# A change to a kernel

A Trainium2 kernel in raw Bass. Each change is traced through the code before it is run; then its result is given, and at the end why.

## The inputs

From the reference program:

~~~python
kernel_name = 'mk_hybrid_d1_jaxref_r8_9f1d19'
~~~

The reference program's inputs, by name, type and shape:

~~~text
L0_attn_a_x: float32 [4, 512, 256]
L0_attn_a_Wq: float32 [256, 256]
L0_attn_a_bq: float32 [256]
L0_attn_a_Wk: float32 [256, 256]
L0_attn_a_bk: float32 [256]
L0_attn_a_Wv: float32 [256, 256]
L0_attn_a_bv: float32 [256]
L0_attn_a_Wo: float32 [256, 256]
L0_attn_a_bo: float32 [256]
L0_attn_b_Wv: float32 [256, 256]
L0_attn_b_Wg: float32 [256, 256]
L0_attn_b_bg: float32 [256]
L0_attn_b_Wq: float32 [256, 256]
L0_attn_b_bq: float32 [256]
L0_attn_b_Wo: float32 [256, 256]
L0_ffn_W1: float32 [1024, 256]
L0_ffn_W2: float32 [256, 1024]
L0_ffn_W3: float32 [1024, 256]
~~~

## The kernel

This version passes the check below. Parts that the changes do not touch are left out, as marked.

~~~python
from contextlib import ExitStack
import concourse.bass as bass
from concourse import mybir
F32 = mybir.dt.float32
F32R = mybir.dt.float32r
ALU = mybir.AluOpType
ACT = mybir.ActivationFunctionType
AX = mybir.AxisListType
P = 128
BATCH, SEQ, D = 4, 512, 256
HEADS, HD = 16, 16
HID = 1024
TT = SEQ // P
KD = D // P
GROUPS = 4
GH = HEADS // GROUPS
PAIRS = HEADS // 2
FT = HID // P
STEPS = PAIRS * TT
# ... lines 20 to 29 left out
HALF = 64
# ... lines 31 to 33 left out
DMA = 16
# ... lines 35 to 38 left out
QDMAS = 6 * DMA
def build(nc, x, wq, wk, wv, wo, bqk_d, bv, bo, mv_, mg, mq, bgq_d, mo, w1, w2, w3, ident_d, had_d, out):
    ctx = ExitStack()
    with ctx:
        def sb(name, shape, dt=F32):
            return ctx.enter_context(nc.sbuf_tensor(name, shape, dt))
        def sem(name):
            return ctx.enter_context(nc.semaphore(name))
        X = sb("X", [P, BATCH * TT, D])
        XNs = sb("XNs", [P, TT, D])
        xf = sb("xf", [P, KD, SEQ])
        xTh = sb("xTh", [P, 2, KD, SEQ], F32R)
        xTl = sb("xTl", [P, 2, KD, SEQ], F32R)
        ring = sb("ring", [P, 2, 2, PAIRS, SEQ], F32R)
        PR = sb("PR", [P, 8, SEQ])
        Vp = sb("Vp", [P, TT, HEADS, 2 * HD])
        vst = sb("vst", [P, TT, D])
        qf = sb("qf", [P, 2, SEQ])
        qh = sb("qh", [P, 2, SEQ], F32R)
        ql = sb("ql", [P, 2, SEQ], F32R)
        OT = sb("OT", [P, SEQ // 32, 32])
        OTn = sb("OTn", [P, SEQ // 32, 32])
        AOf = sb("AOf", [P, SEQ])
        AOh = sb("AOh", [P, 4, SEQ], F32R)
        AOl = sb("AOl", [P, 4, SEQ], F32R)
        WAh = sb("WAh", [P, 3, KD, D], F32R)
        WAl = sb("WAl", [P, 3, KD, D], F32R)
        WOh = sb("WOh", [P, 2, D], F32R)
        WOl = sb("WOl", [P, 2, D], F32R)
        W2h = sb("W2h", [P, FT, D], F32R)
        W2l = sb("W2l", [P, FT, D], F32R)
        bqk = sb("bqk", [P, 4])
        bgq = sb("bgq", [P, 4])
        bvt = sb("bvt", [P, D])
        bot = sb("bot", [P, D])
        ident = sb("ident", [P, P])
        had = sb("had", [P, P])
        mxr = sb("mxr", [P, 2, 2, 2 * TT])
        ms = sb("ms", [P, 2, 2, 2 * TT])
        mT = sb("mT", [32, P])
        rec = sb("rec", [P, SEQ // 32])
# ... lines 80 to 82 left out
        rstd = sb("rstd", [P, BATCH * TT])
        eps = sb("eps", [P, BATCH * TT])
        mhalf = sb("mhalf", [P, BATCH * TT])
        decay = sb("decay", [P, 1])
# ... lines 87 to 92 stand in the diff
        def parts(slot):
            v = ring[:, :, :, :, :].rearrange("p u q a n -> p (u q a n)")
            n = KD * HID
            return v[:, 2 * slot * n:(2 * slot + 1) * n], v[:, (2 * slot + 1) * n:(2 * slot + 2) * n]
        def quarter(slot, i):
            return tuple(v[:, i * SEQ:(i + 1) * SEQ] for v in parts(slot))
        x_in = [sem(f"x_in{b}") for b in range(BATCH)]
        wqk_in, wv_in, wo_in, bias_in, ident_in, const_in, w2_in, ones_in = (
# ... lines 101 to 108 stand in the diff
        qk_ready, qk_f, qk_hi, qk_lo, v_ready, v_copied, vp_ready, bo_added = (
            sem(n) for n in ("qk_ready", "qk_f", "qk_hi", "qk_lo", "v_ready", "v_copied", "vp_ready", "bo_added"))
        ring_in = [sem(f"ring_in{n}") for n in range(4)]
        s1_ready, max_done, mh_done, ml_done, mps_ready, mt_ready, mrow_in = (
            sem(n) for n in ("s1_ready", "max_done", "mh_done", "ml_done", "mps_ready", "mt_ready", "mrow_in"))
        st_ready, exp_done, av_done, ot_done, rec_done, otn_done, aof_ready, aoh_done, aol_done, wo_ready, x_done = (
            sem(n) for n in ("st_ready", "exp_done", "av_done", "ot_done", "rec_done", "otn_done", "aof_ready",
                             "aoh_done", "aol_done", "wo_ready", "x_done"))
        scr_w = [sem(f"scr_w{g}") for g in range(3)]
        w_in = [sem(f"w_in{g}") for g in range(3)]
        lhi_done, llo_done, mem_hi, mem_lo = (sem(n) for n in ("lhi_done", "llo_done", "mem_hi", "mem_lo"))
        g_ready, u_ready, sg_done, hf_done, hh_done, hl_done, y_ready = (
            sem(n) for n in ("g_ready", "u_ready", "sg_done", "hf_done", "hh_done", "hl_done", "y_ready"))
        bg_ready, bq_ready, bv_ready, bsg_done, bsq_done, bst2_done, scan_done, load_done, lh_done, ll_done = (
            sem(n) for n in ("bg_ready", "bq_ready", "bv_ready", "bsg_done", "bsq_done", "bst2_done", "scan_done",
                             "load_done", "lh_done", "ll_done"))
        out_done = sem("out_done")
        def rows(qk, n_part, blk):
            return [slice(HALF * blk + i, HALF * blk + KROWS, 3) for i, p in enumerate(ROW_OF[qk]) if p == n_part]
        def by_half(v, raw):
# ... lines 129 to 165 stand in the diff
                for blk in range(2):
                    r = HALF * blk + MROW
                    sp.dma_start(ring[r:r + 2, b % 2, QI, 2 * g:2 * g + 2, :].bitcast(F32),
                                 mT[16 * blk:16 * blk + 16, :]).then_inc(mrow_in, DMA)
            def weights_in(w):
                sp.wait_ge(scr_w[w], (4 if w == W_MEM else 1) * DMA)
                sp.dma_start(parts(w)[1].bitcast(F32), wscr[w, :, :]).then_inc(w_in[w], DMA)
            def layout(w, j, k, src):
# ... lines 174 to 193 stand in the diff
                    if b == BATCH - 1 and s == 0:
                        sp.wait_ge(st_ready, 2 * STEPS * b)
                        weights_in(W_UP)
                        weights_in(W_LIN)
                    if s % 8 == MAX_AT:
                        S = (STEPS * b + s + LEAD) // 8 - 1
                        if S < LAST_GROUP:
                            max_rows(S)
                    if b < BATCH - 1:
                        for n in range(4):
                            if s == QK_AT[n] + 2:
                                ring_load(b + 1, n)
            sp.wait_ge(st_ready, 2 * STEPS * BATCH)
            weights_in(W_MEM)
            ov = out.rearrange("b (t p) d -> b p t d", p=P)
            for c in range(BATCH):
                sp.wait_ge(x_done, 2 * (3 * BATCH + c + 1))
                sp.dma_start(ov[c, :, :, :], X[:, c * TT:(c + 1) * TT, :]).then_inc(out_done, DMA)
            sp.wait_ge(out_done, DMA * BATCH)
        @block.tensor
        def _(pe):
            def mm(dst, lhsT, rhs, start, stop):
                return nc.tensor.matmul(dst, lhsT, rhs, start=start, stop=stop, skip_group_check=True)
            def split_mm(dst, pairs, start=True, stop=True):
                n = 3 * len(pairs)
                ops = [(l, r) for ll, lh, rl, rh in pairs for l, r in ((ll, rh), (lh, rl), (lh, rh))]
                for i, (l, r) in enumerate(ops):
                    last = mm(dst, l, r, start and i == 0, stop and i == n - 1)
                return last
            def ln_transpose(dt, bank):
                for t in range(TT):
                    last = nc.tensor.transpose(bank[:, t * P:(t + 1) * P], XNs[:, t, dt * P:(dt + 1) * P], ident[:, :])
                last.then_inc(lnT_ready, 1)
            def xt(par, kt):
                return xTl[:, par, kt, :], xTh[:, par, kt, :]
            def project_qk(b, n, part, bank=MB):
                w, m = n % 2, n // 2 * P
                ops = [(1, 1, 0), (1, 1, 1), (0, 1, 0), (0, 1, 1), (0, 0, 0), (0, 0, 1)]
                for i in part:
                    lo, r, kt = ops[i]
                    if i == 4:
                        pe.wait_ge(x_lo, 2 * (b + 1))
                    lhsT = (WAl if lo else WAh)[:, w, kt, m:m + P]
                    last = mm(bank, lhsT, xt(0, kt)[r], i == 0, i == 5)
                if 5 in part:
                    last.then_inc(qk_ready, 1)
            def project_v(b, half, part, bank=MB):
                ops = [(t, kt, l, w) for t in range(2) for kt in range(KD) for l, w in ((0, WAh), (1, WAl), (1, WAh))]
                for i in range(6 * part, 6 * part + 6):
                    t, kt, l, w = ops[i]
                    tok = (2 * half + t) * P
                    last = mm(bank[:, t * D:(t + 1) * D], xt(0, kt)[l][:, tok:tok + P], w[:, 2, kt, :],
                              i % 6 == 0, i % 6 == 5)
                if part == 1:
                    last.then_inc(v_ready, 1)
            def out_projection(half, part, bank=MB):
                for t in range(2):
                    ts = slice((2 * half + t) * P, (2 * half + t + 1) * P)
                    last = split_mm(bank[:, t * D:(t + 1) * D],
                                    [(AOl[:, 2 + part, ts], AOh[:, 2 + part, ts], WOl[:, part, :], WOh[:, part, :])],
                                    part == 0 and t == 0, part == 1)
                if part == 1:
                    last.then_inc(wo_ready, 1)
            def score_qk(U, h):
                b, p, t = U // STEPS, U % STEPS // TT, U % TT
                i, blk = 2 * U + h, 1 - h
                r = HALF * blk
                mm(PS[:, QK0 + i % 3, :], ring[r:r + KROWS, b % 2, QI, p, t * P:(t + 1) * P],
                   ring[r:r + KROWS, b % 2, KI, p, :], True, True).then_inc(s1_ready, 1)
            def score_kq(K, h):
# ... lines 264 to 266 left out
                mm(PS[:, KQ0 + j % 3, :], ring[r:r + MROW + 2, b % 2, KI, p, kt * P:(kt + 1) * P],
                   ring[r:r + MROW + 2, b % 2, QI, p, :], True, True).then_inc(st_ready, 1)
            def wait_qk(U, h):
                if U % 16 == 0 and h == 0:
                    b, mt = U // STEPS, U % STEPS // 16
                    pe.wait_ge(ring_in[2 * mt], QDMAS * (b + 1))
                    pe.wait_ge(ring_in[2 * mt + 1], QDMAS * (b + 1))
                if 2 * U + h >= 3:
                    pe.wait_ge(max_done, 2 * U + h - 2)
# ... lines 276 to 282 left out
            def weigh_values(a):
# ... lines 284 to 287 left out
                    pe.wait_ge(vp_ready, S + 1)
                    if S:
                        pe.wait_ge(ot_done, S)
                for j in range(GH):
# ... lines 292 to 297 stand in the diff
                ln_transpose(dt, PS[:, dt, :])
# ... lines 299 to 325 stand in the diff
                    wait_kq(K, h)
                    if K + LEAD < STEPS * BATCH:
                        wait_qk(K + LEAD, h)
                    score_kq(K, h)
# ... lines 330 to 332 left out
                        weigh_values((K - 3) // 2)
                for dt in range(KD):
                    if s == LN_AT[dt]:
                        pe.wait_ge(xns_ready, b + 2)
# ... lines 337 to 352 stand in the diff
                            pe.wait_ge(v_copied, 2 * (b + 2))
                        nc.tensor.transpose(MB[0:32, 0:P], ms[:, :, :, :].rearrange("p a b k -> p (a b k)"),
                                            ident[:, :]).then_inc(mps_ready, 1)
                if b < BATCH - 1:
                    for n in range(4):
                        if s == QK_AT[n]:
                            if n == 0:
                                pe.wait_ge(x_hi, 2 * (b + 2))
                                pe.wait_ge(mt_ready, (K + LEAD) // 8)
# ... lines 362 to 368 stand in the diff
                    for half in range(2):
                        if s == V_AT[half]:
                            if half == 0:
                                pe.wait_ge(mt_ready, (K + LEAD - 1) // 8)
                            else:
                                pe.wait_ge(v_copied, 2 * (b + 1) + 1)
                        if s in (V_AT[half], V_AT[half] + 1):
                            project_v(b + 1, half, s - V_AT[half])
                if b:
                    for half in range(2):
                        if s == OUT_AT[half]:
# ... lines 380 to 386 stand in the diff
                                pe.wait_ge(x_done, 2 * b - 1)
                        if s in (OUT_AT[half], OUT_AT[half] + 1):
                            out_projection(half, s - OUT_AT[half])
            weigh_values(STEPS * BATCH // 2 - 1)
            def attention_out():
                pe.wait_ge(aol_done, 2 * BATCH)
                for half in range(2):
                    for part in range(2):
                        out_projection(half, part, PS[:, 6 + half, :])
            def ffn_chunk(n, f0, par, last, left=None, left_at=0):
                w1h, w1l = (v.rearrange("p (k n) -> p k n", k=KD) for v in parts(W_UP))
                w3h, w3l = (v.rearrange("p (k n) -> p k n", k=KD) for v in parts(W_LIN))
                def down(f):
                    if f == 0:
                        pe.wait_ge(x_done, 2 * (n + BATCH) - 2 * (n == 0))
                    pe.wait_ge(hl_done, FT * f0 + f + 1)
                    for t in range(TT):
                        ts = slice(t * P, (t + 1) * P)
                        last_ = split_mm(PS[:, 4 + t // 2, t % 2 * D:(t % 2 + 1) * D],
                                         [(AOl[:, f % 4, ts], AOh[:, f % 4, ts], W2l[:, f, :], W2h[:, f, :])],
                                         f == 0 and t % 2 == 0, f == FT - 1)
                        if f == FT - 1 and t % 2:
                            last_.then_inc(y_ready, 1)
                pe.wait_ge(x_lo, 2 * (n + BATCH + 1))
                for f in range(FT):
                    fs = slice(f * P, (f + 1) * P)
                    if FT * f0 + f >= 2:
                        pe.wait_ge(hf_done, FT * f0 + f - 1)
                    for bank, wl, wh, ready in ((f % 2, w1l, w1h, g_ready), (2 + f % 2, w3l, w3h, u_ready)):
                        split_mm(PS[:, bank, :], [(wl[:, k, fs], wh[:, k, fs]) + xt(par, k) for k in range(KD)])\
                            .then_inc(ready, 1)
# ... lines 418 to 429 left out
            def memory_phase():
                wh, wl = (v.rearrange("p (w k n) -> p w k n", w=4, k=KD) for v in parts(W_MEM))
                tiles = ((1, bg_ready), (0, bv_ready), (2, bq_ready))
                def products(par, m, w, x_lo_part, x_hi_part, ready=None):
                    ms_ = slice(m * P, (m + 1) * P)
                    ops = [(wt[:, w, k, ms_], xTh[:, par, k, :]) for k in range(KD) for wt in (wl, wh)] * x_hi_part
                    ops += [(wh[:, w, k, ms_], xTl[:, par, k, :]) for k in range(KD)] * x_lo_part
                    for i, (l, r) in enumerate(ops):
                        last = mm(PS[:, 3 * m + w, :], l, r, i == 0 and x_hi_part, i == len(ops) - 1 and x_lo_part)
                    if ready:
                        last.then_inc(ready, 1)
                def load_out(c, m):
                    pe.wait_ge(ll_done, KD * c + m + 1)
                    for t in range(TT):
                        ts = slice(t * P, (t + 1) * P)
                        last = split_mm(PS[:, 6 + t // 2, t % 2 * D:(t % 2 + 1) * D],
                                        [(AOl[:, m, ts], AOh[:, m, ts], wl[:, 3, m, :], wh[:, 3, m, :])],
                                        m == 0 and t % 2 == 0, m == KD - 1)
                        if m == KD - 1 and t % 2:
                            last.then_inc(y_ready, 1)
                pe.wait_ge(x_lo, 2 * (2 * BATCH + 1))
                for w, ready in tiles:
                    products(0, 0, w, True, True, ready)
                pe.wait_ge(x_done, 4 * BATCH)
                for c in range(BATCH):
                    n = BATCH + c
                    for w, ready in tiles:
                        if w == 2:
                            pe.wait_ge(xns_ready, n + BATCH + 2)
# ... lines 459 to 465 stand in the diff
                        for w, _ in tiles:
                            products(1 - c % 2, 0, w, False, True)
                        load_out(c, 1)
                        pe.wait_ge(x_lo, 2 * (n + BATCH + 2))
                        for w, ready in tiles:
# ... lines 471 to 477 stand in the diff
            pe.wait_ge(mem_lo, 4)
            last_load_out = memory_phase()
            for c in range(BATCH):
                ffn_chunk(2 * BATCH + c, BATCH + c, c % 2, c == BATCH - 1, last_load_out if c == 0 else None)
        @block.scalar
        def _(act):
            def hi(dst, src, scale=1.0):
                return nc.scalar.activation(dst, src, ACT.Copy, scale=scale)
            def ln_evacuate(L, dt, bank):
                act.wait_ge(lnT_ready, 2 * L + dt + 1)
# ... lines 488 to 501 stand in the diff
                act.wait_ge(v_ready, 2 * b + half + 1)
                if b:
                    act.wait_ge(vp_ready, 4 * b)
                hi(vst[:, 2 * half:2 * half + 2, :].rearrange("p t n -> p (t n)"), bank).then_inc(v_copied, 1)
            def max_evacuate(S):
                act.wait_ge(mps_ready, S + 1)
                if S:
                    act.wait_ge(mrow_in, 2 * DMA * S)
                hi(mT[:, :], MB[0:32, 0:P]).then_inc(mt_ready, 1)
            act.dma_start(qf[:, 0, :].rearrange("p (k n) -> p k n", k=KD),
                          wq.rearrange("(k p) n -> p k n", p=P)).then_inc(wqk_in, DMA)
            act.dma_start(qf[:, 1, :].rearrange("p (k n) -> p k n", k=KD),
                          wk.rearrange("(k p) n -> p k n", p=P)).then_inc(wqk_in, DMA)
            act.dma_start(xf[:, 0, :].rearrange("p (k n) -> p k n", k=KD),
                          wv.rearrange("(k p) n -> p k n", p=P)).then_inc(wv_in, DMA)
            for blk in range(2):
                act.dma_start(bqk[HALF * blk:HALF * blk + HALF, :], bqk_d.rearrange("(k b) c -> b k c", b=2)[blk, :, :])\
                    .then_inc(bias_in, DMA)
            act.wait_ge(wqk_in, 2 * DMA)
            for i in range(2):
                hi(by_half(WAh[:, i, :, :], False), by_half(qf[:, i, :], True)).then_inc(whi_done, 1)
            act.wait_ge(wv_in, DMA)
            hi(WAh[:, 2, :, :].rearrange("p k n -> p (k n)"), xf[:, 0, :]).then_inc(whi_done, 1)
            act.wait_ge(wlo_done, 3)
            for dt in range(KD):
                act.wait_ge(lnT_ready, dt + 1)
# ... lines 528 to 548 stand in the diff
                for blk in range(2):
                    j = 2 * K + blk
# ... lines 551 to 558 stand in the diff
                    if s == LN_AT[dt]:
                        ln_evacuate(b + 1, dt, MB)
                    if s == LN_AT[dt] + 1:
                        ln_hi(b + 1, dt, 0)
                if s % 8 == MAX_AT and (K + LEAD) // 8 - 1 < LAST_GROUP:
                    max_evacuate((K + LEAD) // 8 - 1)
                if s == 6 and b:
                    act.wait_ge(aof_ready, 2 * b)
                    hi(AOh[:, 3, :], AOf[:, :]).then_inc(aoh_done, 1)
                if s == 22:
# ... lines 569 to 571 left out
                    hi(AOh[:, 2, :], AOf[:, :]).then_inc(aoh_done, 1)
                if b < BATCH - 1:
# ... lines 574 to 578 left out
                    for half in range(2):
                        if s == V_AT[half] + 1:
                            v_evacuate(b + 1, half)
            act.wait_ge(aof_ready, 2 * BATCH)
            hi(AOh[:, 3, :], AOf[:, :]).then_inc(aoh_done, 1)
            def ffn_chunk(n, f0, par, last):
                for f in range(FT):
                    act.wait_ge(g_ready, FT * f0 + f + 1)
                    nc.scalar.activation(PR[:, f % 2, :], PS[:, f % 2, :], ACT.Silu).then_inc(sg_done, 1)
                    act.wait_ge(hf_done, FT * f0 + f + 1)
                    if n == 0 and f == 2:
                        act.wait_ge(wo_ready, 2 * BATCH)
                    hi(AOh[:, f % 4, :], PR[:, 2 + f % 2, :]).then_inc(hh_done, 1)
# ... lines 592 to 595 left out
            def mem_chunk(n, par):
                c0 = n - BATCH
                def sigmoid(dst, bank, bias, ready, m, done):
                    act.wait_ge(ready, KD * c0 + m + 1)
                    nc.scalar.activation(dst, bank, ACT.Sigmoid, bias=bias).then_inc(done, 1)
# ... lines 601 to 604 left out
                def load_hi(m):
                    act.wait_ge(load_done, KD * c0 + m + 1)
                    hi(AOh[:, m, :], PR[:, 4 + m, :]).then_inc(lh_done, 1)
# ... lines 608 to 625 left out
        def _(dve):
# ... lines 627 to 630 left out
            def moments(n0, count, n):
                dve.wait_ge(bst_done, n)
                pause()
                for t in range(count):
                    last = nc.vector.bn_aggr(mom[:, n0 + t, :], bst[:, n0 + t, :])
                last.then_inc(mom_done, 1)
            def statistics(X0, n0, count, n):
                for t in range(count):
                    last = tile_statistics(X0 + t, n0 + t)
                last.then_inc(bst_done, 1)
                moments(n0, count, n)
# ... lines 642 to 644 left out
            def normalise(X0, n0, L):
                if L:
                    dve.wait_ge(lnT_ready, 2 * L)
                for t in range(TT):
                    last = normalise_tile(X0 + t, n0 + t, t)
                last.then_inc(xns_ready, 1)
            def lo(dst, src, h):
                return nc.vector.tensor_tensor(dst, src, h.bitcast(F32), ALU.subtract)
            def row_max(U):
                S, p, t = U // 8, U // TT % 2, U % TT
                for h in range(2):
                    i, blk = 2 * U + h, 1 - h
                    dve.wait_ge(s1_ready, i + 1)
                    if U % 8 == 0 and h == 0 and S >= 2:
                        dve.wait_ge(ml_done, S - 1)
                    nc.vector.tensor_reduce(mxr[:, S % 2, blk, TT * p + t:TT * p + t + 1], PS[:, QK0 + i % 3, :], AX.X,
                                            ALU.max, negate=True).then_inc(max_done, 1)
            nc.vector.memset(AOf[:, :], 1.0).then_inc(one_done, 1)
            nc.vector.memset(OTn[:, :, :], 0.0).then_inc(zero_done, 1)
            nc.vector.memset(decay[:, :], DECAY)
            dve.wait_ge(x_in[0], DMA)
            statistics(0, 0, TT, 1)
            for i in range(3):
                if i == 2:
                    dve.wait_ge(rstd_done, 1)
                    normalise(0, 0, 0)
                dve.wait_ge(whi_done, i + 1)
                if i == 2:
                    lo(WAl[:, i, :, :].rearrange("p k n -> p (k n)"), xf[:, 0, :],
                       WAh[:, i, :, :].rearrange("p k n -> p (k n)")).then_inc(wlo_done, 1)
                else:
                    lo(by_half(WAl[:, i, :, :], False), by_half(qf[:, i, :], True), by_half(WAh[:, i, :, :], False))\
                        .then_inc(wlo_done, 1)
# ... lines 678 to 706 stand in the diff
                    dve.wait_ge(otn_done, S)
                else:
                    dve.wait_ge(wol_done, 1)
                nc.vector.transpose(OT[:, :, :].rearrange("p a c -> p (a c)"), OB).then_inc(ot_done, 1)
# ... lines 711 to 713 left out
            def transpose_back(S):
# ... lines 715 to 717 left out
                nc.vector.transpose(AOf[:, :], OTn[:, :, :].rearrange("p a c -> p (a c)")).then_inc(aof_ready, 1)
            def add_attention(b, half, bank=MB):
                dve.wait_ge(wo_ready, 2 * b + half + 1)
                dve.wait_ge(bo_added, b + 1)
                v = X[:, TT * b + 2 * half:TT * b + 2 * half + 2, :].rearrange("p t n -> p (t n)")
                nc.vector.tensor_tensor(v, v, bank, ALU.add).then_inc(x_done, 1)
# ... lines 724 to 728 left out
            for K in range(STEPS * BATCH):
# ... lines 730 to 732 left out
                S = K // 8 - 1
# ... lines 734 to 740 left out
                            dve.wait_ge(ones_in, 4 * DMA)
                        transpose_back(S)
                if b:
                    if s == OUT_AT[0] + 1:
# ... lines 745 to 752 stand in the diff
                    t = s - STAT_AT
                    if t == 0:
                        dve.wait_ge(x_done, 2)
                    done = tile_statistics(t, t)
# ... lines 757 to 760 left out
                if b < BATCH - 1 and NORM_AT <= s < NORM_AT + 4:
                    t, c = s - NORM_AT, (b + 2) % BATCH
                    if t == 0:
                        dve.wait_ge(rstd_done, (3, 4, 5)[b])
# ... lines 765 to 770 left out
            S = LAST_GROUP - 1
# ... lines 772 to 776 left out
            def ffn_chunk(n, f0, c4, X0, last, split_mem=False, prepared=False):
                for f in range(FT):
                    dve.wait_ge(u_ready, FT * f0 + f + 1)
                    dve.wait_ge(sg_done, FT * f0 + f + 1)
                    nc.vector.tensor_tensor(PR[:, 2 + f % 2, :], PR[:, f % 2, :], PS[:, 2 + f % 2, :], ALU.mult)\
                        .then_inc(hf_done, 1)
                    dve.wait_ge(hh_done, FT * f0 + f + 1)
                    lo(AOl[:, f % 4, :], PR[:, 2 + f % 2, :], AOh[:, f % 4, :]).then_inc(hl_done, 1)
# ... lines 785 to 791 left out
                    if f == 3 and not last:
                        dve.wait_ge(rstd_done, n + 6)
# ... lines 794 to 841 left out
        def _(pool):
            def reciprocal_deviation(n0, count, n):
# ... lines 844 to 847 left out
                nc.gpsimd.tensor_tensor(rstd[:, n0:n0 + count], veps[:, n0:n0 + count], mhalf[:, n0:n0 + count], ALU.pow)\
                    .then_inc(rstd_done, 1)
            def lo(dst, src, h):
                return nc.gpsimd.tensor_tensor(dst, src, h.bitcast(F32), ALU.subtract)
            def x_lo_part(L, dt, par):
                pool.wait_ge(x_hi, 2 * L + dt + 1)
                lo(xTl[:, par, dt, :], xf[:, dt, :], xTh[:, par, dt, :]).then_inc(x_lo, 1)
            def qk_lo_part(b, n):
                pool.wait_ge(qk_hi, 4 * b + n + 1)
                lo(ql[:, n % 2, :], qf[:, n % 2, :], qh[:, n % 2, :]).then_inc(qk_lo, 1)
            def split_max(S):
                pool.wait_ge(max_done, 16 * (S + 1))
                if S:
                    pool.wait_ge(mps_ready, S)
                m = mxr[:, S % 2, :, :]
                nc.gpsimd.tensor_copy(ms[:, :, 0, :].bitcast(F32R), m).then_inc(mh_done, 1)
                pool.wait_ge(mh_done, S + 1)
                nc.gpsimd.tensor_tensor(ms[:, :, 1, :].bitcast(F32R), m, ms[:, :, 0, :], ALU.subtract).then_inc(ml_done, 1)
            def place_values(b, g):
                pool.wait_ge(v_copied, 2 * b + 2)
# ... lines 868 to 870 left out
                nc.gpsimd.tensor_tensor(Vp[:, :, GH * g:GH * (g + 1), 0:HD],
                                        vst[:, :, cs].rearrange("p t (h c) -> p t h c", c=HD),
                                        bvt[:, cs].rearrange("p (h c) -> p h c", c=HD).unsqueeze(1)
                                        .broadcast_to([P, TT, GH, HD]), ALU.add).then_inc(vp_ready, 1)
            def divide(S):
# ... lines 876 to 879 left out
                nc.gpsimd.tensor_tensor(OTn[:, :, c:c + HD], OT[:, :, 0:HD],
                                        rec[:, :].unsqueeze(2).broadcast_to([P, SEQ // 32, HD]), ALU.mult)\
                    .then_inc(otn_done, 1)
            def output_lo(n):
                pool.wait_ge(aoh_done, n)
                lo(AOl[:, 2 + (n - 1) % 2, :], AOf[:, :], AOh[:, 2 + (n - 1) % 2, :]).then_inc(aol_done, 1)
            def add_bo(b):
                pool.wait_ge(xns_ready, b + 1)
                v = X[:, TT * b:TT * (b + 1), :]
                nc.gpsimd.tensor_tensor(v, v, bot[:, :].unsqueeze(1).broadcast_to([P, TT, D]), ALU.add).then_inc(bo_added, 1)
            nc.gpsimd.memset(mhalf[:, :], -0.5)
            nc.gpsimd.memset(eps[:, :], EPS).then_inc(pool_init, 1)
            nc.gpsimd.memset(Vp[:, :, :, HD:HD + 1], 1.0).then_inc(pool_init, 1)
# ... lines 893 to 899 stand in the diff
                            .rearrange("p (m u r) -> p m u r", u=2, r=r * D) for h in (st % 2, 1 - st % 2))
                if st:
                    pool.wait_ge(fly_done, st)
# ... lines 903 to 919 stand in the diff
                for dt in range(KD):
                    if s == LN_AT[dt] + 1:
                        x_lo_part(b + 1, dt, 0)
                if s % 8 == 3 and (K + 5) // 8 < LAST_GROUP:
                    split_max((K + 5) // 8)
# ... lines 925 to 931 left out
                    place_values(b, GROUPS - 1)
                if b < BATCH - 1:
                    for n in range(4):
                        if s == QK_AT[n] + 3:
# ... lines 936 to 943 stand in the diff
                if s == 31:
                    add_bo(b)
                if b == BATCH - 1 and 4 <= s < 12:
# ... lines 947 to 949 left out
                    lo(raw, raw.bitcast(F32), h).then_inc(llo_done, 1)
# ... lines 951 to 958 left out
def kernel(**inputs):
# ... lines 960 to 963 left out
    a = {k.split("_", 1)[1]: np.asarray(v) for k, v in inputs.items()}
    order = np.arange(D).reshape(2, HEADS // 2, HD).transpose(0, 2, 1).reshape(-1)
    wo = np.zeros((GROUPS, GH, 32, D), np.float32)
    wo[:, :, :HD, :] = a["attn_a_Wo"].T.reshape(GROUPS, GH, HD, D)
    bqk = np.stack([a["attn_a_bq"][order].reshape(KD, P), a["attn_a_bk"][order].reshape(KD, P)], 1).reshape(2 * KD, P).T
    bgq = np.concatenate([a["attn_b_bg"].reshape(KD, P), a["attn_b_bq"].reshape(KD, P)]).T
    had = np.ones((1, 1), np.float32)
    while had.shape[0] < P:
        had = np.block([[had, had], [had, -had]])
# ... lines 973 to 980 left out
    args = {k: nc.dram_tensor(f"in_{k}", v.shape, mb.dt.from_np(v.dtype), kind="ExternalInput").ap()
            for k, v in arrays.items()}
    args["out"] = nc.dram_tensor("out_0", [BATCH, SEQ, D], F32, kind="ExternalOutput").ap()
# ... lines 984 to 986 left out
~~~

## The check

Each version is built for the chip and then run in the instruction-level simulator with its race detector on. The run must end, and the outputs must be finite and agree with the reference within bounds. A version can fail by a data race, a semaphore race, a deadlock, NaN or inf, wrong values, a read of memory that it has not written, or a refusal by the build. The simulator fills memory that was never written with NaN and refuses most reads of bytes that still belong to an earlier tile.

## Change 1, to the kernel above

~~~diff
--- before.py
+++ after.py
@@ -87,6 +87,7 @@
         spare = sb("spare", [P, 1])
         PS = ctx.enter_context(nc.psum_tensor("PS", [P, 8, SEQ], F32))
         KQ0, QK0 = 0, 3
+        QK_BANK, V_BANK, HAD_BANK = (2, 6, 7, 0), (1, 2), (0, 1, 2, 6)
         OB, MB = PS[:, 6, :], PS[:, 7, :]
         wscr = nc.dram_tensor("weight_scratch", [3, P, KD * HID], F32, kind="Internal").ap()
         W_UP, W_LIN, W_MEM = range(3)
@@ -101,8 +102,8 @@
             sem(n) for n in ("wqk_in", "wv_in", "wo_in", "bias_in", "ident_in", "const_in", "w2_in", "ones_in"))
         one_done, zero_done, vone_done, pool_init, whi_done, wlo_done, wol_done = (
             sem(n) for n in ("one_done", "zero_done", "vone_done", "pool_init", "whi_done", "wlo_done", "wol_done"))
-        had_ready, had_copied, fly_done, w2h_done, w2l_done = (
-            sem(n) for n in ("had_ready", "had_copied", "fly_done", "w2h_done", "w2l_done"))
+        had_ready, fly_done, w2h_done, w2l_done = (
+            sem(n) for n in ("had_ready", "fly_done", "w2h_done", "w2l_done"))
         bst_done, mom_done, veps_done, rstd_done, xns_ready, lnT_ready, x_f, x_hi, x_lo = (
             sem(n) for n in ("bst_done", "mom_done", "veps_done", "rstd_done", "xns_ready", "lnT_ready", "x_f", "x_hi",
                              "x_lo"))
@@ -129,37 +130,46 @@
             if raw:
                 return v.rearrange("p (c k b) -> p c b k", b=2, k=HALF)
             return v.rearrange("p k (c n) -> p (k c) n", n=P).rearrange("p c (b k) -> p c b k", b=2)
+        def split_tile(b, n, part):
+            t, more = ((qh, AOh), (ql, AOl))[part]
+            return more[:, n % 2, :] if b == 0 and n > 1 else t[:, n % 2, :]
+        def ring_rows(b, n, part):
+            mt, qk = n // 2, n % 2
+            return [(ring[r, b % 2, qk, 4 * mt:4 * mt + 4, :].bitcast(F32),
+                     split_tile(b, n, part)[HALF * blk:HALF * blk + HALF, :].bitcast(F32))
+                    for blk in range(2) for r in rows(qk, part, blk)]
+        def hadamard_part(j):
+            return X[:, 2 * TT + 2 * j:2 * TT + 2 * j + 2, :].rearrange("p t n -> p (t n)")
         block = ctx.enter_context(nc.Block())
         @block.sync
         def _(sp):
             xv = x.rearrange("b (t p) d -> b p t d", p=P)
             sp.dma_start(X[:, 0:TT, :], xv[0, :, :, :]).then_inc(x_in[0], DMA)
             sp.dma_start(ident[:, :], ident_d).then_inc(ident_in, DMA)
+            sp.dma_start(had[:, :], had_d).then_inc(w2_in, DMA)
             sp.dma_start(PR[:, 0:4, :].rearrange("p a (u n) -> p (a u) n", n=D),
                          w2.rearrange("(f p) n -> p f n", p=P)).then_inc(w2_in, DMA)
-            sp.dma_start(had[:, :], had_d).then_inc(w2_in, DMA)
             sp.wait_ge(one_done, 1)
             for u in range(2):
                 for blk in range(2):
                     r = HALF * blk + MROW
                     sp.dma_start(ring[r:r + 2, u, KI, :, :].bitcast(F32),
                                  AOf[0:2, :].unsqueeze(1).broadcast_to([2, PAIRS, SEQ])).then_inc(ones_in, DMA)
+            sp.dma_start(X[:, TT:2 * TT, :], xv[1, :, :, :]).then_inc(x_in[1], DMA)
+            sp.dma_start(bvt[:, :], bv.partition_broadcast(P)).then_inc(const_in, DMA)
+            sp.dma_start(bot[:, :], bo.partition_broadcast(P)).then_inc(const_in, DMA)
+            sp.dma_start(bgq[:, :], bgq_d).then_inc(const_in, DMA)
             for e in range(2):
                 for j in range(GH):
                     r = 32 * j + HD * e
                     sp.dma_start(OT[r:r + HD, :, :].rearrange("p a c -> p (a c)").rearrange("p (g n) -> p g n", n=D),
                                  wo.rearrange("(g e) (j c) n -> e j c g n", e=2, c=32)[e, j, 0:HD, :, :])\
                         .then_inc(wo_in, DMA)
-            sp.dma_start(X[:, TT:2 * TT, :], xv[1, :, :, :]).then_inc(x_in[1], DMA)
-            def ring_load(b, n):
-                mt, qk = n // 2, n % 2
-                for part, t, ready in ((0, qh, qk_hi), (1, ql, qk_lo)):
-                    sp.wait_ge(ready, 4 * b + n + 1)
-                    for blk in range(2):
-                        for r in rows(qk, part, blk):
-                            sp.dma_start(ring[r, b % 2, qk, 4 * mt:4 * mt + 4, :].bitcast(F32),
-                                         t[HALF * blk:HALF * blk + HALF, n % 2, :].bitcast(F32))\
-                                .then_inc(ring_in[n], DMA)
+            def ring_load(b, n, which=(0, 1)):
+                for part in which:
+                    sp.wait_ge((qk_hi, qk_lo)[part], 4 * b + n + 1)
+                    for args in ring_rows(b, n, part):
+                        sp.dma_start(*args).then_inc(ring_in[n], DMA)
             def max_rows(S):
                 b, g = S // GROUPS, S % GROUPS
                 sp.wait_ge(mt_ready, S + 1)
@@ -174,20 +184,19 @@
                 sp.dma_start(wscr[w, :, j * SEQ:(j + k) * SEQ].rearrange("p (k n) -> p k n", k=KD),
                              src.rearrange("(k p) n -> p k n", p=P)).then_inc(scr_w[w], DMA)
             ring_load(0, 0)
-            ring_load(0, 1)
-            sp.dma_start(bvt[:, :], bv.partition_broadcast(P)).then_inc(const_in, DMA)
-            sp.dma_start(bot[:, :], bo.partition_broadcast(P)).then_inc(const_in, DMA)
-            sp.dma_start(bgq[:, :], bgq_d).then_inc(const_in, DMA)
+            ring_load(0, 1, (1,))
             ring_load(0, 2)
             ring_load(0, 3)
-            for b in range(2, BATCH):
-                sp.dma_start(X[:, b * TT:(b + 1) * TT, :], xv[b, :, :, :]).then_inc(x_in[b], DMA)
             max_rows(0)
             for b in range(BATCH):
                 for s in range(STEPS):
                     if b == 0 and s == 0:
                         layout(W_UP, 0, 4, w1)
                         layout(W_LIN, 0, 4, w3)
+                    if b == 0 and s == 15:
+                        sp.wait_ge(w2l_done, FT // 2)
+                        for c in range(2, BATCH):
+                            sp.dma_start(X[:, c * TT:(c + 1) * TT, :], xv[c, :, :, :]).then_inc(x_in[c], DMA)
                     if b == 0 and s == 20:
                         for j, src in enumerate((mv_, mg, mq, mo)):
                             layout(W_MEM, j, 1, src)
@@ -292,6 +301,11 @@
                     last = mm(OB[32 * j:32 * j + 32, :], Vp[:, kt, GH * g + j, :], PR[:, (4 * a + j) % 8, :],
                               kt == 0, kt == TT - 1)
                 last.then_inc(av_done, 1)
+            def keep_busy(count, bank, n):
+                for _ in range(count):
+                    mm(bank[:, 0:n], AOf[:, 0:P], AOf[:, 0:n], True, True)
+            pe.wait_ge(one_done, 1)
+            keep_busy(7, MB, SEQ)
             pe.wait_ge(ident_in, DMA)
             pe.wait_ge(xns_ready, 1)
             for dt in range(KD):
@@ -299,27 +313,32 @@
             pe.wait_ge(wlo_done, 3)
             pe.wait_ge(x_hi, 2)
             for n in range(4):
-                if n == 2:
-                    pe.wait_ge(w2_in, 2 * DMA)
-                    pe.wait_ge(x_f, 2)
-                    for j in range(FT // 2):
-                        last = mm(PS[:, (0, 1, 6, 7)[j], :], had[:, :], PR[:, j, :], True, True)
-                    last.then_inc(had_ready, 1)
-                project_qk(0, n, range(6), PS[:, 2 + n, :])
-            pe.wait_ge(had_copied, 1)
+                project_qk(0, n, range(6), PS[:, QK_BANK[n], :])
             for half in range(2):
+                if half:
+                    pe.wait_ge(qk_lo, 1)
                 for part in range(2):
-                    project_v(0, half, part, PS[:, half, :])
-            pe.wait_ge(qk_f, 4)
+                    project_v(0, half, part, PS[:, V_BANK[half], :])
+            keep_busy(3, PS[:, 5, :], SEQ)
             pe.wait_ge(qk_hi, 4)
+            pe.wait_ge(qk_lo, 4)
             for U in range(LEAD):
                 for h in range(2):
                     wait_qk(U, h)
                     score_qk(U, h)
-            pe.wait_ge(ml_done, 1)
-            nc.tensor.transpose(MB[0:32, 0:P], ms[:, :, :, :].rearrange("p a b k -> p (a b k)"), ident[:, :])\
-                .then_inc(mps_ready, 1)
-            pe.wait_ge(v_copied, 2)
+                if U == 2:
+                    pe.wait_ge(fly_done, 3)
+                    pe.wait_ge(v_copied, 2)
+                if U in (2, 3, 4, 5):
+                    j = U - 2
+                    mm(PS[:, HAD_BANK[j], :], had[:, :], PR[:, 4 + j, :], True, True).then_inc(had_ready, 1)
+                elif U < 8:
+                    keep_busy(1, MB, D)
+                elif U == 8:
+                    pe.wait_ge(ml_done, 1)
+                    nc.tensor.transpose(MB[0:32, 0:P], ms[:, :, :, :].rearrange("p a b k -> p (a b k)"), ident[:, :])\
+                        .then_inc(mps_ready, 1)
+            pe.wait_ge(w2h_done, FT // 2)
             for K in range(STEPS * BATCH):
                 b, s = K // STEPS, K % STEPS
                 for h in range(2):
@@ -337,16 +356,16 @@
                         if dt == 0:
                             pe.wait_ge(mt_ready, min(GROUPS * b + 1, LAST_GROUP))
                         else:
-                            pe.wait_ge(x_f, 2 * (b + 1) + 1)
+                            pe.wait_ge(x_f, 2 * b + 1)
                         ln_transpose(dt, MB)
                 if s % 8 == MAX_AT:
                     S = (K + LEAD) // 8 - 1
                     if S < LAST_GROUP:
                         pe.wait_ge(ml_done, S + 1)
                         if s // 8 == 0:
-                            pe.wait_ge(x_f, 2 * (b + 2))
+                            pe.wait_ge(x_f, 2 * (b + 1))
                         elif s // 8 == 1 and b < BATCH - 1:
-                            pe.wait_ge(qk_f, 4 * (b + 1) + 3)
+                            pe.wait_ge(qk_f, 4 * b + 3)
                         elif s // 8 == 2 and b:
                             pe.wait_ge(x_done, 2 * b)
                         elif s // 8 == 3 and b < BATCH - 1:
@@ -362,7 +381,7 @@
                             elif n == 3:
                                 pe.wait_ge(mt_ready, (K + LEAD - 1) // 8)
                             else:
-                                pe.wait_ge(qk_f, 4 * (b + 1) + n)
+                                pe.wait_ge(qk_f, 4 * b + n)
                             project_qk(b + 1, n, range(3))
                         if s == QK_AT[n] + 1:
                             project_qk(b + 1, n, range(3, 6))
@@ -380,7 +399,7 @@
                             if half == 0:
                                 pe.wait_ge(aol_done, 2 * b)
                                 if b < BATCH - 1:
-                                    pe.wait_ge(qk_f, 4 * (b + 2))
+                                    pe.wait_ge(qk_f, 4 * (b + 1))
                                 else:
                                     pe.wait_ge(mt_ready, (K + LEAD) // 8 - 1)
                             else:
@@ -459,7 +478,7 @@
                             for dt in range(KD):
                                 ln_transpose(dt, PS[:, 6 + dt, :])
                         products(c % 2, 1, w, True, True, ready)
-                    pe.wait_ge(x_f, 2 * (n + BATCH + 2))
+                    pe.wait_ge(x_f, 2 * (n + BATCH + 1))
                     load_out(c, 0)
                     if c < BATCH - 1:
                         pe.wait_ge(x_hi, 2 * (n + BATCH + 2))
@@ -471,7 +490,7 @@
                             products(1 - c % 2, 0, w, True, False, ready)
                 return lambda: load_out(BATCH - 1, 1)
             pe.wait_ge(llo_done, 8)
-            pe.wait_ge(w2l_done, 1)
+            pe.wait_ge(w2l_done, FT // 2)
             pe.wait_ge(max_done, 2 * STEPS * BATCH)
             for c in range(BATCH):
                 ffn_chunk(c, c, c % 2, False, attention_out if c == 0 else None, 1)
@@ -488,14 +507,14 @@
                 act.wait_ge(x_lo, 2 * L - 1 + dt)
                 hi(xf[:, dt, :], bank).then_inc(x_f, 1)
             def ln_hi(L, dt, par):
-                act.wait_ge(x_f, 2 * L + dt + 1)
+                act.wait_ge(x_f, 2 * (L - 1) + dt + 1)
                 hi(xTh[:, par, dt, :], xf[:, dt, :]).then_inc(x_hi, 1)
             def qk_evacuate(b, n):
                 act.wait_ge(qk_ready, 4 * b + n + 1)
                 act.wait_ge(qk_lo, 4 * b + n - 1)
                 nc.scalar.activation(qf[:, n % 2, :], MB, ACT.Identity, bias=bqk[:, n:n + 1]).then_inc(qk_f, 1)
             def qk_split(b, n):
-                act.wait_ge(qk_f, 4 * b + n + 1)
+                act.wait_ge(qk_f, 4 * (b - 1) + n + 1)
                 act.wait_ge(ring_in[(n + 2) % 4], QDMAS * (b + (n > 1)))
                 hi(qh[:, n % 2, :], qf[:, n % 2, :]).then_inc(qk_hi, 1)
             def v_evacuate(b, half, bank=MB):
@@ -528,21 +547,22 @@
                 hi(xTh[:, 0, dt, :], PS[:, dt, :]).then_inc(x_hi, 1)
             act.wait_ge(bias_in, 2 * DMA)
             for n in range(4):
-                if n == 2:
-                    act.wait_ge(had_ready, 1)
-                    for j in range(FT // 2):
-                        last = hi(PR[:, j, :], PS[:, (0, 1, 6, 7)[j], :], 1.0 / HID ** 0.5)
-                    last.then_inc(had_copied, 1)
                 act.wait_ge(qk_ready, n + 1)
-                if n > 1:
-                    act.wait_ge(ring_in[n - 2], QDMAS)
-                nc.scalar.activation(qh[:, n % 2, :], PS[:, 2 + n, :], ACT.Identity, bias=bqk[:, n:n + 1]).then_inc(qk_hi, 1)
+                nc.scalar.activation(split_tile(0, n, 0), PS[:, QK_BANK[n], :], ACT.Identity, bias=bqk[:, n:n + 1])\
+                    .then_inc(qk_hi, 1)
+                if n == 1:
+                    act.wait_ge(qk_hi, 2)
+                    for args in ring_rows(0, 1, 0):
+                        act.dma_start(*args).then_inc(ring_in[1], DMA)
             for half in range(2):
-                v_evacuate(0, half, PS[:, half, :])
+                v_evacuate(0, half, PS[:, V_BANK[half], :])
             act.wait_ge(wo_in, 8 * DMA)
             hi(WOh[:, :, :].rearrange("p g n -> p (g n)"), OT[:, :, :].rearrange("p a c -> p (a c)")).then_inc(whi_done, 1)
-            act.wait_ge(fly_done, 3)
-            hi(W2h[:, :, :].rearrange("p f n -> p (f n)"), PR[:, 4:8, :].rearrange("p a n -> p (a n)")).then_inc(w2h_done, 1)
+            for j in range(FT // 2):
+                act.wait_ge(had_ready, j + 1)
+                hi(hadamard_part(j), PS[:, HAD_BANK[j], :], 1.0 / HID ** 0.5)
+                hi(W2h[:, 2 * j:2 * j + 2, :].rearrange("p f n -> p (f n)"), PS[:, HAD_BANK[j], :], 1.0 / HID ** 0.5)\
+                    .then_inc(w2h_done, 1)
             max_evacuate(0)
             for K in range(STEPS * BATCH):
                 b, s = K // STEPS, K % STEPS
@@ -551,8 +571,6 @@
                     act.wait_ge(st_ready, j + 1)
                     if blk == 0 and K % 2 == 0 and K >= 4:
                         act.wait_ge(av_done, K // 2 - 1)
-                    if K == 2 and blk == 0:
-                        act.wait_ge(w2l_done, 1)
                     nc.scalar.activation(PR[:, j % 8, :], PS[:, KQ0 + j % 3, :], ACT.Exp, scale=HD ** -0.5)\
                         .then_inc(exp_done, 1)
                 for dt in range(KD):
@@ -678,29 +696,19 @@
             dve.wait_ge(wlo_done, 3)
             for dt in range(KD):
                 dve.wait_ge(x_hi, dt + 1)
-                nc.vector.tensor_copy(xf[:, dt, :], PS[:, dt, :]).then_inc(x_f, 1)
-            for dt in range(KD):
-                dve.wait_ge(x_f, dt + 1)
-                lo(xTl[:, 0, dt, :], xf[:, dt, :], xTh[:, 0, dt, :]).then_inc(x_lo, 1)
+                lo(xTl[:, 0, dt, :], PS[:, dt, :], xTh[:, 0, dt, :]).then_inc(x_lo, 1)
+            dve.wait_ge(bias_in, 2 * DMA)
             for n in range(4):
-                if n == 2:
-                    dve.wait_ge(x_in[1], DMA)
-                    statistics(TT, TT, TT, 2)
-                if n == 0:
-                    dve.wait_ge(bias_in, 2 * DMA)
-                else:
-                    dve.wait_ge(qk_lo, n)
                 dve.wait_ge(qk_hi, n + 1)
-                nc.vector.tensor_scalar(qf[:, n % 2, :], PS[:, 2 + n, :], bqk[:, n:n + 1], None, ALU.add).then_inc(qk_f, 1)
-                dve.wait_ge(qk_f, n + 1)
-                if n > 1:
-                    dve.wait_ge(ring_in[n - 2], QDMAS)
-                lo(ql[:, n % 2, :], qf[:, n % 2, :], qh[:, n % 2, :]).then_inc(qk_lo, 1)
+                nc.vector.scalar_tensor_tensor(split_tile(0, n, 1), PS[:, QK_BANK[n], :], bqk[:, n:n + 1],
+                                               split_tile(0, n, 0).bitcast(F32), ALU.add, ALU.subtract)\
+                    .then_inc(qk_lo, 1)
+            dve.wait_ge(x_in[1], DMA)
+            statistics(TT, TT, TT, 2)
             for U in range(LEAD):
                 row_max(U)
-                if U == 8:
-                    dve.wait_ge(rstd_done, 2)
-                    normalise(TT, TT, 1)
+            dve.wait_ge(rstd_done, 2)
+            normalise(TT, TT, 1)
             def transpose_out(S):
                 dve.wait_ge(av_done, 4 * S + 4)
                 if S:
@@ -745,8 +753,8 @@
                         add_attention(b - 1, 0)
                     if s == OUT_AT[1] + 2:
                         add_attention(b - 1, 1)
-                if b == 0 and s in (10, 14):
-                    c = 2 + (s == 14)
+                if b == 0 and s in (18, 21):
+                    c = 2 + (s == 21)
                     dve.wait_ge(x_in[c], DMA)
                     statistics(TT * c, TT * c, TT, c + 1)
                 if b == 2 and STAT_AT <= s < STAT_AT + 4:
@@ -893,7 +901,7 @@
             nc.gpsimd.memset(Vp[:, :, :, HD + 1:], 0.0).then_inc(vone_done, 1)
             pool.wait_ge(pool_init, 2)
             reciprocal_deviation(0, TT, 1)
-            pool.wait_ge(had_copied, 1)
+            pool.wait_ge(w2_in, 2 * DMA)
             for st in range(3):
                 r = 1 << st
                 src, dst = (PR[:, 4 * h:4 * h + 4, :].rearrange("p a n -> p (a n)")
@@ -903,17 +911,14 @@
                 nc.gpsimd.tensor_tensor(dst[:, :, 0, :], src[:, :, 0, :], src[:, :, 1, :], ALU.add)
                 nc.gpsimd.tensor_tensor(dst[:, :, 1, :], src[:, :, 0, :], src[:, :, 1, :], ALU.subtract).then_inc(fly_done, 1)
             reciprocal_deviation(TT, TT, 2)
-            split_max(0)
             pool.wait_ge(const_in, 3 * DMA)
             pool.wait_ge(vone_done, 1)
             for g in range(GROUPS):
                 place_values(0, g)
+            split_max(0)
             pool.wait_ge(whi_done, 4)
             lo(WOl[:, :, :].rearrange("p g n -> p (g n)"), OT[:, :, :].rearrange("p a c -> p (a c)"),
                WOh[:, :, :].rearrange("p g n -> p (g n)")).then_inc(wol_done, 1)
-            pool.wait_ge(w2h_done, 1)
-            lo(W2l[:, :, :].rearrange("p f n -> p (f n)"), PR[:, 4:8, :].rearrange("p a n -> p (a n)"),
-               W2h[:, :, :].rearrange("p f n -> p (f n)")).then_inc(w2l_done, 1)
             pool.wait_ge(zero_done, 1)
             for K in range(STEPS * BATCH):
                 b, s = K // STEPS, K % STEPS
@@ -936,8 +941,13 @@
                             qk_lo_part(b + 1, n)
                     if PLACE_AT + 2 <= s < PLACE_AT + 5:
                         place_values(b + 1, s - PLACE_AT - 2)
-                if b == 0 and s in (11, 15):
-                    c = 2 + (s == 15)
+                if b == 0 and 4 <= s < 4 + FT // 2:
+                    j = s - 4
+                    pool.wait_ge(w2h_done, j + 1)
+                    lo(W2l[:, 2 * j:2 * j + 2, :].rearrange("p f n -> p (f n)"), hadamard_part(j),
+                       W2h[:, 2 * j:2 * j + 2, :].rearrange("p f n -> p (f n)")).then_inc(w2l_done, 1)
+                if b == 0 and s in (19, 22):
+                    c = 2 + (s == 22)
                     reciprocal_deviation(TT * c, TT, c + 1)
                 if b == 2 and s == STAT_AT + 5:
                     reciprocal_deviation(0, TT, 5)
~~~

### Trace

1. Hunks in order.
- Bank tables: QK_BANK=(2,6,7,0), V_BANK=(1,2), HAD_BANK=(0,1,2,6). `had_copied` is removed.
- Helpers: `split_tile` (qh/ql for n=0,1; AOh/AOl rows 0,1 for n=2,3 of batch 0), `ring_rows`, and `hadamard_part(j)` (X tiles 8+2j, 9+2j).
- SP: had, X[1] and the constants load earlier, the n=1 hi rows leave SP, and X[2], X[3] load at s=15 behind `w2l_done`.
- PE: `keep_busy`, new banks, Hadamard products at U=2..5, max transpose at U=8, x_f counts down by 2, qk_f down by 4, `w2l_done` to 4.
- ACT: unshared QK split, its own DMA for n=1, W2h in four pieces, K==2 wait removed.
- DVE: xTl straight from PSUM, a fused `scalar_tensor_tensor`, statistics and normalise moved.
- Pool: butterflies before the matmul, split_max after place_values, W2l at s=4..7, deviations at s=19, 22.

2. keep_busy. It reads AOf, written by `memset(AOf[:, :], 1.0).then_inc(one_done, 1)`, behind `pe.wait_ge(one_done, 1)`. The operands are fp32 [128,128] and at most [128,512], so the output is at most one 2 KiB bank. The first seven go to bank 7, untouched by others so far. Three go to bank 5, whose next user is score i=2, also on PE. At U=0,1,6,7 it writes bank 7 = QK_BANK[2]; ACT and DVE have finished there by `qk_hi, 4` and `qk_lo, 4`. AOf is rewritten by `transpose_back`, which depends on attention output from PE's later loop. No overlap.

3. Start-up banks. Transposes go to banks 0 and 1; ACT makes xTh, then DVE waits x_hi dt+1 and reads the same bank, so the two readers are never together. `project_qk` n=0 goes to bank 2 and waits x_lo 2 at i=4, so by n=3 bank 0 has been read by both. V half 0 uses bank 1 under the same wait. V half 1 uses bank 2 = QK_BANK[0]: `pe.wait_ge(qk_lo, 1)` covers DVE, and DVE itself waited qk_hi 1, which covers ACT. For each n, DVE reads after `dve.wait_ge(qk_hi, n + 1)`. Clean.

4. Is the fused operation legal? in0 is PSUM, in1 is SBUF F32R viewed as F32, and the scalar is bqk [P,1]. The Trainium skill (PSUM) limits VectorE to one PSUM tensor input, and there is one. The value is (q+bias)-hi, the same as before. bias_in is waited by both engines.

5. Ring loads for batch 0. n=0 reads qh[:,0]/ql[:,0]; n=2 reads AOh[:,0]/AOl[:,0]. The sum for ring_in[1] is still six DMAs: the hi part from ACT after `act.wait_ge(qk_hi, 2)`, the lo part from SP after qk_lo 2. Every wait asks for a full multiple of QDMAS, so the two issuers cannot satisfy it in part. Batch 1 increments on it need project_qk(1,..), which PE issues after its own wait for ring_in[1] at U=0.

6. Is overwriting qh safe? `act.wait_ge(ring_in[(n + 2) % 4], ...)` for b=1,n=0 waits ring_in[2], yet qh[:,0] was last read by the ring_in[0] transfers. HWDGE completion is not FIFO per issuing engine, so that wait is not relied on here. The chain that orders it is PE: `wait_qk(0,0)` takes ring_in[0] and ring_in[1] at QDMAS, then project_qk(1,0) raises qk_ready, then qk_evacuate, then qk_split. The same chain covers ql through Pool's qk_hi wait. AOh/AOl rows 0,1 are next written in the FFN, after PE's U=16 wait on ring_in[2], ring_in[3]. Ordered.

7. Counts. x_f now starts at L=1: total through L is 2L. ln_hi asks 2(L-1)+dt+1. PE at b: dt=1 asks 2b+1 (L=b+1 first half), max transpose 2(b+1). Memory phase: L=n+BATCH+1, asks 2(n+BATCH+1). qk_f: after batch b+1, 4(b+1); PE asks 4b+n, 4b+3, 4(b+1); qk_split 4(b-1)+n+1. All agree. Uses in left-out lines, such as PE 418 to 429, cannot be checked. x_lo and qk_lo keep their old totals.

8. W2 path. Pool waits w2_in 32 (had and w2). Stages: PR[0:4] to PR[4:8], back, then to PR[4:8] again. The mixing over f and the had product over partitions act on different axes, so swapping them keeps the result. PE waits `fly_done, 3` and v_copied 2 at U=2, then reads PR[4+j] into banks 0,1,2,6; V banks 1,2 are copied, QK banks 0,6 are done by qk_lo 4. ACT copies each bank to X and then W2h, incrementing on the second; ScalarE is strict FIFO, so the first write is behind it. Pool subtracts into W2l at s=4..7 after `w2h_done, j + 1`.
PE waits w2h_done 4 before the loop, freeing banks 0,1,2,6. Exp writes PR only after ACT has met had_ready 4, so the removed K==2 wait is not missed.

9. X staging. hadamard_part covers tiles 8..15, batches 2 and 3, with 2×256=512 columns matching the bank. SP loads those only after `sp.wait_ge(w2l_done, FT // 2)`, whose four increments follow Pool's reads. DVE statistics at s=18, 21 wait x_in[c].

10. Deadlock. PE U=2 needs fly_done (DMA and Pool only) and v_copied (ACT, after V). ACT's V waits only on PE products; its DMA needs only its own qk_hi. PE at U=8 needs ml_done 1: Pool reaches split_max(0) after deviation 2 (DVE statistics, before row_max), const_in, and place_values (v_copied 2); max_done 16 comes from DVE U=0..7. Pool's WOl follows whi_done 4, which needs wo_in, issued by SP before its ring loads. DVE normalise comes last, needing rstd_done 2, already passed by Pool. PE's w2h_done 4 comes from ACT before max_evacuate(0). No cycle.

11. Late statistics. SP at s=15 waits on Pool's s=7 work. DVE at s=18 then waits on SP, whose earlier ring loads need Pool up to about s=15, which needs nothing from DVE at 18. Normalise for batch 2 at NORM_AT waits rstd_done 3, which needs s=18 statistics first on the same DVE queue. NORM_AT is on a left-out line; if below 18 this would hang. b=2 has the same shape, with STAT_AT+5 on Pool feeding rstd_done 5. The printed lines show no fault.

12. Weighing. No certain fault was met. The riskiest new access is the reuse of qh in batch 1 with a wait on another ring semaphore, closed by `pe.wait_ge(ring_in[2 * mt], QDMAS * (b + 1))` ahead of project_qk(1,0). What remains is the unseen NORM_AT and unseen x_f uses. The forecast is that the version passes.

Verdict before the run: it passes the check (chance of passing: 85 in 100).

### Result

The version passed the check. It also gave the right result on a Trainium2 chip.

## Why change 1 passed

A near version failed with a data race:

~~~text
PsumBankConflict: PSUM bank conflict (core 0): PE WRITE(PS) and the earlier Activation READ(PS) both use PSUM bank 7, partitions 0-31, and nothing orders them: the earlier instruction is Activation instruction #17 and engine PE is only synchronized with Activation instructions through #12.
Prior Instruction I-4213 : ACT Activation wait:S[qk_ready]>=3 out=[dt.float32r@AOh_set:[[2048, 128], [1, 512]]] in=[dt.float32@PS_set+3584:[[4096, 128], [1, 512]], dt.float32@bqk_set+2:[[4, 128], [1, 1]], 1, 0] func=ActivationFunctionType.Identity  update:S[qk_hi]++1
[cut]
~~~

From that version to this one:

~~~diff
--- before.py
+++ after.py
@@ -321,4 +321,6 @@
                     project_v(0, half, part, PS[:, V_BANK[half], :])
             keep_busy(3, PS[:, 5, :], SEQ)
+            pe.wait_ge(qk_hi, 4)
+            pe.wait_ge(qk_lo, 4)
             for U in range(LEAD):
                 for h in range(2):
@@ -327,16 +329,14 @@
                 if U == 2:
                     pe.wait_ge(fly_done, 3)
-                    pe.wait_ge(qk_lo, 4)
                     pe.wait_ge(v_copied, 2)
                 if U in (2, 3, 4, 5):
                     j = U - 2
                     mm(PS[:, HAD_BANK[j], :], had[:, :], PR[:, 4 + j, :], True, True).then_inc(had_ready, 1)
-                elif U != 8:
+                elif U < 8:
                     keep_busy(1, MB, D)
-                else:
+                elif U == 8:
                     pe.wait_ge(ml_done, 1)
                     nc.tensor.transpose(MB[0:32, 0:P], ms[:, :, :, :].rearrange("p a b k -> p (a b k)"), ident[:, :])\
                         .then_inc(mps_ready, 1)
-                    pe.wait_ge(mt_ready, 1)
             pe.wait_ge(w2h_done, FT // 2)
             for K in range(STEPS * BATCH):
~~~

Bank 7 (`MB`) is the weak place. `QK_BANK` puts the n=2 projection there, ACT reads it in the evacuation that waits `qk_ready` 3, DVE reads it in the fused subtraction, and PE then writes it with `keep_busy(1, MB, D)` at U=0 and 1. The lines that keep this right are `pe.wait_ge(qk_hi, 4)` and `pe.wait_ge(qk_lo, 4)` ahead of the `LEAD` loop.

The near version had `qk_lo` 4 only inside `if U == 2:`. At U=0 PE had met only `qk_lo` 1 and the ring waits for n=0 and n=1, which say nothing of n=2. Its message names ACT's read at PS+3584, which is bank 7, with `wait:S[qk_ready]>=3`. The PE write is not printed, but by the code the only PE writes to bank 7 between the n=2 projection and the `qk_lo` 4 wait at U=2 are the `keep_busy` calls at U=0 and 1. The rule, from the message and the PSUM page, is that two engines on one bank and quadrant must be ordered.

The other hunk stops `keep_busy` after U=8, so nothing in this loop writes bank 7 behind the max transpose. The dropped `mt_ready` wait is then covered by `pe.wait_ge(mt_ready, min(GROUPS * b + 1, LAST_GROUP))` before `ln_transpose`. The near version on a chip: not run.

The trace in hindsight. The forecast was right. Step 2 decided it: it lists bank 7 writes at U=0,1,6,7 and closes them with `qk_hi, 4` and `qk_lo, 4`, the very waits the near version lacked before the loop. Step 12 ranked the `qh` reuse as riskier, a matter of ranking only. Step 10 is wrong in one detail: it calls `fly_done` "DMA and Pool only", yet Pool's butterflies stand behind `reciprocal_deviation(0, TT, 1)`, which, as the same step says of deviation 2, rests on DVE statistics. Those first statistics wait on DMA `x_in[0]`, so no cycle follows. 

The trace left one place unexamined: bank 7 after U=8, where ACT's `max_evacuate(0)` reads it and `mt_ready` guards PE's next write.

Step 11 rested on the left-out `NORM_AT` and a guess ("about s=15"); step 7 left unseen `x_f` uses open. The pass settles both for this build. Step 8's reliance on ACT order for the X copy raised no fault in the simulator, and the chip result was right.

To carry over. When filler matmuls or new bank tables put PE writes into a PSUM bank that ACT and DVE evacuate, check that PE is ordered after both readers' last reads of that bank before the first such write, not a few trips into the loop.
